# A change to a kernel

A Trainium2 kernel in raw Bass. Each change is traced through the code before it is run; then its result is given, and at the end why.

## The inputs

From the reference program:

~~~python
kernel_name = 'mk_hybrid_d1_jaxref_r4_37da21'
~~~

The reference program's inputs, by name, type and shape:

~~~text
L0_attn_a_x: float32 [2, 2048, 256]
L0_attn_a_Wqkv: float32 [256, 192]
L0_attn_a_Wout: float32 [64, 256]
L0_attn_a_bout: float32 [256]
L0_attn_b_Wq: float32 [256, 256]
L0_attn_b_bq: float32 [256]
L0_attn_b_Wk: float32 [256, 256]
L0_attn_b_bk: float32 [256]
L0_attn_b_Wv: float32 [256, 256]
L0_attn_b_bv: float32 [256]
L0_attn_b_Wo: float32 [256, 256]
L0_attn_b_bo: float32 [256]
L0_ffn_ln_gamma: float32 [256]
L0_ffn_ln_beta: float32 [256]
L0_ffn_abel_w: float32 [256, 256]
L0_ffn_abel_b: float32 [256]
L0_ffn_moe_gate_w: float32 [256, 8]
L0_ffn_moe_gate_b: float32 [8]
L0_ffn_ew1: float32 [8, 256, 512]
L0_ffn_eb1: float32 [8, 512]
L0_ffn_ew2: float32 [8, 512, 256]
L0_ffn_eb2: float32 [8, 256]
L0_ffn_gens: float32 [3, 256, 256]
L0_ffn_gc_w: float32 [512, 1]
L0_ffn_gc_b: float32 [1]
~~~

## The kernel

This version passes the check below. Parts that the changes do not touch are left out, as marked.

~~~python
from contextlib import ExitStack
import concourse.bass as bass
from concourse import mybir
F32, BF16, I32 = mybir.dt.float32, mybir.dt.bfloat16, mybir.dt.int32
ACT, ALU, AX = mybir.ActivationFunctionType, mybir.AluOpType, mybir.AxisListType
P = 128
EPS = 1e-5
BANK = 512
LOWEST = -3.0e38
def build(nc, d, out):
    B, N, C = d["L0_attn_a_x"].shape
    HD = d["L0_attn_a_Wout"].shape[0]
    E, _, H = d["L0_ffn_ew1"].shape
# ... lines 14 to 17 left out
    NT = T // P
    BT = N // P
    KC = C // P
    HC = H // P
    GT = BANK // P
    NG = NT // GT
    SLOTS = 2 * T // P + E - 1
    REGION = T + P
    CW = C + 2
    WORK = 7176
    ROUTE = 672
    QROW = 32
    ctx = ExitStack()
    with ctx:
        def sb(name, shape, dt=F32):
            return ctx.enter_context(nc.sbuf_tensor(name, shape, dt))
        taken = []
        def sem(name):
            taken.append(nc.alloc_semaphore(name))
            return taken[-1]
# ... lines 38 to 41 left out
        xs = sb("xs", [P, NT, C])
        xh = sb("xh", [P, NT, CW])
# ... lines 44 to 57 stand in the diff
        wvo = sb("wvo", [P, KC, C])
        qbias = sb("qbias", [P, KC])
        ident = sb("ident", [P, P])
        identb = sb("identb", [P, P], BF16)
        causal = sb("causal", [P, P], BF16)
        tri = sb("tri", [P, P], BF16)
        onesb = sb("onesb", [P, P], BF16)
        onesf = sb("onesf", [1, P])
# ... lines 66 to 72 left out
        ctxm = sb("ctxm", [HD + 1, B, C])
        wout = sb("wout", [HD, C])
        hmask = sb("hmask", [HD, HD])
        work = sb("work", [P, WORK])
        bank = ctx.enter_context(nc.psum_tensor("bank", [P, 8, BANK], F32))
        xg = nc.dram_tensor("slots_in", (E * REGION + P, CW), F32).ap()
        yg = nc.dram_tensor("results", (2 * T + 2 * P, CW), F32).ap()
        x_in = sem("x_in")
        class Arena:
            def __init__(self, flat):
                self.flat, self.at = flat, 0
            def take(self, *shape, dt=F32, rows=P):
                n = 1
                for s in shape:
                    n *= s
                w = n if dt in (F32, I32) else (n + 1) // 2
                v = self.flat[0:rows, self.at:self.at + w]
                self.at += w
                assert self.at <= self.flat.shape[1], self.at
                if dt != F32:
                    v = v.bitcast(dt)
                if len(shape) == 2:
                    v = v.rearrange("p (a b) -> p a b", a=shape[0])
                if len(shape) == 3:
                    v = v.rearrange("p (a b c) -> p a b c", a=shape[0], b=shape[1])
                return v
# ... lines 99 to 104 stand in the diff
            return bank[:, b:b + n, :].rearrange("p a b -> p (a b)")
        def copy(eng, o, i, scale=1.0):
# ... lines 107 to 132 stand in the diff
            gsum = a2.take(NROT * KC)
            gmx, gall = a2.take(1), a2.take(1)
            thr = a2.take(24)
            cmp = a2.take(24)
            sf, scf, scale = a2.take(1), a2.take(1), a2.take(1)
            sqi = a2.take(1, dt=I32)
            ki = a2.take(24, dt=I32)
            ei, bi = a2.take(E, dt=I32), a2.take(E, dt=I32)
            ti, ri, zi = a2.take(NT, dt=I32), a2.take(NT, dt=I32), a2.take(1, dt=I32)
            ji = a2.take(SLOTS, dt=I32)
            w_small, w_ew, w_gens, w_proj = sem("w_small"), sem("w_ew"), sem("w_gens"), sem("w_proj")
            zero_ok, zeroed = sem("zero_ok"), sem("blank_tile")
            consts, iotas, order = sem("consts"), sem("iotas"), sem("pool_order")
            bsel_ok, beta_mm, row_ok = sem("bsel_ok"), sem("beta_mm"), sem("row_ok")
            dve = sem("dve_order")
            g_mx, g_all, A_ok, AT_ps, AT_ok = sem("g_mx"), sem("g_all"), sem("A_ok"), sem("AT_ps"), sem("AT_ok")
# ... lines 149 to 155 stand in the diff
            with nc.Block() as block:
                @block.sync
                def _(sp):
                    one = lambda k: d[k].rearrange("(o n) -> o n", o=1)
                    colv = lambda k: d[k].rearrange("(c p) -> p c", p=P)
                    chunked = lambda k: d[k].rearrange("(c p) n -> p c n", p=P)
# ... lines 162 to 171 stand in the diff
                        sp.dma_start(o, i, allow_slow_non_contiguous=True).then_inc(w_small, 16)
                    for h in range(2):
# ... lines 174 to 179 stand in the diff
                    for c in range(HC):
                        sp.dma_start(ew2[:, c, :, :], d["L0_ffn_ew2"][:, c * P:(c + 1) * P, :].rearrange("e p h -> p e h")
                                     ).then_inc(w_ew, 16)
                    sp.wait_ge(zero_ok, 2)
                    sp.dma_start(xg[E * REGION:E * REGION + P, :], zero[:]).then_inc(zeroed, 16)
                    sp.wait_ge(zeroed, 16)
                @block.gpsimd
                def _(pool):
                    n = 0
                    def then(ins):
                        nonlocal n
                        n += 1
                        ins.then_inc(order, 1)
                        pool.wait_ge(order, n)
# ... lines 194 to 197 left out
                    select(ident[:], [[-1, P]], 0, 1, ALU.not_equal, 1.0).then_inc(consts, 1)
# ... lines 199 to 207 left out
                    select(causal[:], [[-1, P]], 0, 1, ALU.is_ge, LOWEST).then_inc(consts, 1)
# ... lines 209 to 216 left out
                    pool.memset(onesf[:], 1.0).then_inc(consts, 1)
# ... lines 218 to 230 left out
                def _(v):
                    n = 0
                    def then(ins):
                        nonlocal n
                        n += 1
                        ins.then_inc(dve, 1)
                        v.wait_ge(dve, n)
                    def parts(o, src, width, rows):
                        r, q = rem[0:rows, 0:width], p2[0:rows, 0:width]
                        then(v.tensor_copy(o[0:rows, :], src))
                        then(v.tensor_tensor(r, src, o[0:rows, :], ALU.subtract))
                        then(v.tensor_copy(q, r))
                        then(v.tensor_copy(o[QROW:QROW + rows, :], q))
                        then(v.tensor_tensor(r, r, q, ALU.subtract))
                        then(v.tensor_copy(o[2 * QROW:2 * QROW + rows, :], r))
# ... lines 246 to 259 left out
                    v.wait_ge(w_gens, 16)
# ... lines 261 to 271 left out
                    for m in range(NROT):
                        v.tensor_scalar(A[:, m], gens[:, m], scale, None, ALU.mult).then_inc(A_ok, 1)
                    v.wait_ge(A_ok, NROT)
                    v.wait_ge(consts, 2)
                    for m in range(NROT):
                        v.scalar_tensor_tensor(X[:, m], A[:, m], 1.0 / HORNER, eye, ALU.mult, ALU.add).then_inc(X_ok, 1)
                    for s, k in enumerate(range(HORNER - 1, 0, -1)):
                        for m in range(NROT):
                            v.wait_ge(horner_ps, NROT * s + m + 1)
                            v.scalar_tensor_tensor(X[:, m], bank[:, m, :].rearrange("p (c j) -> p c j", c=KC), 1.0 / k, eye,
                                                   ALU.mult, ALU.add).then_inc(X_ok, 1)
# ... lines 283 to 290 left out
                    v.wait_ge(rot_Y, 2)
                    v.tensor_copy(R, bank[:, 7, :].rearrange("p (c j) -> p c j", c=KC)).then_inc(rot_ok, 1)
# ... lines 293 to 316 stand in the diff
                    for o, k in zip(w4, "qkvo"):
                        act.dma_start(o, d[f"L0_attn_b_W{k}"].rearrange("(c p) n -> p c n", p=P)).then_inc(w_proj, 16)
                    for q in range(4):
                        ts = slice(q * NT // 4, (q + 1) * NT // 4)
# ... lines 321 to 323 left out
                    act.dma_start(wout[:], d["L0_attn_a_Wout"]).then_inc(x_in, 16)
                    for b in range(B):
                        act.dma_start(ctxm[HD:HD + 1, b, :], d["L0_attn_a_bout"].rearrange("(o n) -> o n", o=1)).then_inc(x_in, 16)
                    for m in range(NROT):
                        act.wait_ge(AT_ps, m + 1)
                        copy(act, AT[:, m], bank[:, m, :].rearrange("p (c j) -> p c j", c=KC)).then_inc(AT_ok, 1)
                    act.wait_ge(s_ok, 1)
                    s = act.value_load(sqi[0:1, 0:1], min_val=1, max_val=24)
                    with act.Fori(0, s) as i:
                        for m in range(NROT):
                            act.wait_ge(sq_T, i * NROT + (m + 1))
                            copy(act, AT[:, m], bank[:, m, :].rearrange("p (c j) -> p c j", c=KC)).then_inc(ET_ok, 1)
                    for q in range(2):
                        act.wait_ge(rot_T, q + 1)
                        copy(act, AT[:, 0], bank[:, 0, :].rearrange("p (c j) -> p c j", c=KC)).then_inc(rot_TS, 1)
                    act.wait_ge(at_ps, 1)
                    copy(act, wa[:], bank[:, 0, :].rearrange("p (c j) -> p c j", c=KC), C ** -0.5).then_inc(at_ok, 1)
                    act.wait_ge(at_ps, 2)
                    copy(act, woT, bank[:, 1, :].rearrange("p (c j) -> p c j", c=KC)).then_inc(at_ok, 1)
                    act.wait_ge(at_ps, 3)
# ... lines 344 to 354 stand in the diff
                        for kc in range(KC):
                            for ic in range(KC):
                                last = pe.transpose(bank[:, b, kc * C + ic * P:kc * C + (ic + 1) * P],
                                                    src[:, ic, kc * P:(kc + 1) * P], ident[:])
# ... lines 359 to 394 left out
                    pe.wait_ge(w_ew, 16 * (KC + HC))
                    pe.wait_ge(bsel_ok, 1)
                    for e in range(E):
                        for c in range(KC):
# ... lines 399 to 408 stand in the diff
                    product(0, wq, wk).then_inc(at_ps, 1)
                    transposed(1, wo, 0).then_inc(at_ps, 1)
# ... lines 411 to 414 left out
                    for j in range(KC):
                        for c in range(KC):
                            last = pe.matmul(bank[:, 6, j:j + 1], wk[:, c, j * P:(j + 1) * P], bqc[:, c:c + 1],
                                             start=(j == 0 and c == 0), stop=(c == KC - 1), skip_group_check=True)
# ... lines 419 to 421 left out
                    for c in range(KC):
                        last = pe.transpose(bank[:, 0, c * E:(c + 1) * E], eb2s[:, c * P:(c + 1) * P], ident[0:E, 0:E])
                    last.then_inc(eb2_T, 1)
                    pe.wait_ge(eb2_TS, 1)
# ... lines 426 to 449 stand in the diff
        class Norm:
            def __init__(self, name, arena):
                self.st = [arena.take(GT, 6) for _ in range(2)]
                self.sum = [arena.take(GT) for _ in range(2)]
                self.dif, self.m2, self.var = arena.take(GT), arena.take(GT), arena.take(GT)
                self.arg = [arena.take(2, GT) for _ in range(2)]
                self.root = [arena.take(2, GT) for _ in range(2)]
                self.stats_ok, self.sums_ok = sem(name + "_stats"), sem(name + "_sums")
                self.var_ok, self.arg_ok, self.root_ok = sem(name + "_var"), sem(name + "_arg"), sem(name + "_root")
            def statistics(self, v, n, tiles):
                u = n % 2
                st, dif, m2, var = self.st[u], self.dif, self.m2, self.var
                for t in range(GT):
                    v.bn_stats(st[:, t, :], tiles[:, t, :]).then_inc(self.stats_ok, 1)
# ... lines 464 to 466 left out
                v.tensor_tensor(m2, st[:, :, 2], st[:, :, 5], ALU.add).then_inc(self.sums_ok, 1)
                v.wait_ge(self.sums_ok, 3 * (n + 1))
                v.scalar_tensor_tensor(dif, dif, 0.25, dif, ALU.mult, ALU.mult).then_inc(self.var_ok, 1)
                v.wait_ge(self.var_ok, 2 * n + 1)
                v.scalar_tensor_tensor(var, m2, 1.0 / C, dif, ALU.mult, ALU.add).then_inc(self.var_ok, 1)
                v.wait_ge(self.var_ok, 2 * n + 2)
                v.tensor_scalar(self.arg[u][:, 0, :], var, EPS, None, ALU.add).then_inc(self.arg_ok, 1)
                v.tensor_scalar(self.arg[u][:, 1, :], var, 1.0 + EPS, EPS * EPS, ALU.mult, ALU.add).then_inc(self.arg_ok, 1)
# ... lines 475 to 488 left out
        def context():
            a = Arena(flat(ab))
            ln = [a.take(GT, C) for _ in range(2)]
            lnT = [a.take(KC, BANK) for _ in range(2)]
            vs = [a.take(GT, HD) for _ in range(2)]
# ... lines 494 to 496 left out
            cm = [a.take(HD, rows=HD) for _ in range(B)]
            nrm = Norm("a", a)
            nb_ok, ln_ok, lnT_ps, lnT_ok = sem("a_nb"), sem("a_ln"), sem("a_lnT_ps"), sem("a_lnT")
            kvq_ps, vq_ok, kmax_ok, ksh_ok = sem("a_kvq_ps"), sem("a_vq"), sem("a_kmax"), sem("a_kshift")
# ... lines 501 to 506 stand in the diff
                    pool.memset(work[HD:HD + 1, 0:T], 1.0).then_inc(ones_ok, 1)
                    pool.wait_ge(ones_ok, 1)
                    for g in range(NG):
                        nrm.roots(pool, g)
                @block.vector
                def _(v):
                    v.wait_ge(x_in, 16 * 8)
                    for g in range(NG + 1):
                        if g < NG:
# ... lines 516 to 522 left out
                            for t in range(GT):
                                v.tensor_scalar(ln[u][:, t, :], xs[:, g * GT + t, :], nrm.root[u][:, 0, t:t + 1],
                                                nb[u][:, t:t + 1], ALU.mult, ALU.add).then_inc(ln_ok, 1)
                        if g >= 1:
# ... lines 527 to 533 left out
                            after(v, ctx_ps, h - 1)
# ... lines 535 to 537 left out
                            v.tensor_reduce(ksum, ks[u], AX.X, ALU.add).then_inc(ksum_ok, 1)
                            v.wait_ge(ksum_ok, 2 * h + 1)
# ... lines 540 to 556 stand in the diff
                            after(act, ctx_ps, h - 1)
                            copy(act, qT[0:HD, h * BANK:(h + 1) * BANK], bank[0:HD, 5, :]).then_inc(vq_ok, 1)
# ... lines 559 to 579 stand in the diff
                            after(pe, ksh_ok, h)
                            after(pe, vq_ok, 2 * h)
                            for t in range(GT):
                                for c in range(KC):
                                    pe.matmul(bank[:, 4, t * 2 * HD:(t + 1) * 2 * HD], lnT[u][:, c, t * P:(t + 1) * P],
                                              wqkv[:, c, HD:3 * HD], start=(c == 0), stop=(c == KC - 1))
                            for c in range(KC):
# ... lines 587 to 605 stand in the diff
            nrm = Norm(f"f{r}", a)
            nb = [a.take(2, GT) for _ in range(2)]
# ... lines 608 to 619 stand in the diff
            cmpn, cmpt, weight = rt.take(E, NT), rt.take(SLOTS, E - 1), rt.take(SLOTS, E - 1)
            tf, row, used = rt.take(SLOTS), rt.take(SLOTS), rt.take(SLOTS)
# ... lines 622 to 625 left out
            x = Arena(flat(xh))
            xr = [x.take(CW) for _ in range(RING)]
            xrT = [x.take(KC, P) for _ in range(2)]
            hid = [x.take(H) for _ in range(2)]
            hidT = [x.take(HC, P) for _ in range(2)]
            yr = [x.take(CW) for _ in range(RING)]
            junk = x.take(C)
            back = [x.take(1, dt=I32) for _ in range(RING)]
            cb = Arena(flat(xh))
# ... lines 635 to 641 stand in the diff
            tails_ok, padded, texp_ok, scat = s("tails"), s("padded"), s("texp"), s("scattered")
            x_ld = [s(f"x_loaded{k}") for k in range(RING)]
# ... lines 644 to 647 left out
            z_ok, ez_ok, gate_ok, y2_ok, xab_ok, y1_ok, x2_ok, o_st = (
                s("z"), s("ez"), s("gate"), s("y2"), s("xab"), s("y1"), s("x2"), s("stored"))
# ... lines 650 to 655 stand in the diff
                    step(j, j % RING, j // RING)
                with eng.Fori(0, TURNS) as i:
# ... lines 658 to 665 left out
            with nc.Block() as block:
                @block.vector
                def _(v):
                    n = 0
                    def then(ins):
                        nonlocal n
                        n += 1
                        ins.then_inc(dve, 1)
                        v.wait_ge(dve, n)
# ... lines 675 to 682 left out
                    def normalise(g):
# ... lines 684 to 691 left out
                        for t in range(GT):
                            v.tensor_scalar(xh[:, g * GT + t, 0:C], xs[:, g * GT + t, :], nrm.root[u][:, 1, t:t + 1],
                                            nb[u][:, 1, t:t + 1], ALU.mult, ALU.add).then_inc(xh_ok, 1)
                    eb = eidx[:].unsqueeze(1).to_broadcast([P, GT, E])
                    def best(src, m, i, onehot):
                        then(v.tensor_reduce(m, src, AX.X, ALU.max))
                        then(v.tensor_tensor(eq, src, cols(m, E), ALU.is_ge))
                        then(v.tensor_tensor(cand, eq, eb, ALU.mult))
# ... lines 700 to 713 stand in the diff
                        then(v.tensor_reduce(csum, cnt[g % 2].rearrange("p t e -> p e t"), AX.X, ALU.add))
                        v.tensor_tensor(run[(g + 1) % 2], run[g % 2], csum, ALU.add).then_inc(run_ok, 1)
# ... lines 716 to 722 stand in the diff
                        then(v.tensor_reduce(posf, mine, AX.X, ALU.add))
                        v.tensor_copy(slot[:, :, tiles(g)], posf).then_inc(slot_ok, 1)
                    then(v.memset(run[0], 0.0))
                    statistics(0)
                    for g in range(NG + 2):
# ... lines 728 to 755 left out
                    v.tensor_copy(trow, row).then_inc(texp_ok, 1)
# ... lines 757 to 791 left out
                    v.wait_ge(gelu_ok, NG)
# ... lines 793 to 801 left out
                    def large(g, t, dense):
# ... lines 803 to 808 left out
                        else:
                            v.wait_ge(y2_ok, i + 1)
                            v.scalar_tensor_tensor(q[:, t, 0, 0:C], q[:, t, 0, 0:C], gw2[g % 2][:, t, 0:1], q[:, t, 1, 0:C],
                                                   ALU.mult, ALU.add).then_inc(y1_ok, 1)
                    for g in range(NG + 1):
                        u = g % 2
                        if g < NG:
# ... lines 816 to 836 left out
                            v.tensor_tensor(gw2[u], wts[:, tiles(g), :], cols(gate[u], 2), ALU.mult).then_inc(gate_ok, 1)
                            v.tensor_tensor(shut[u], z[u], gate[u], ALU.mult).then_inc(gate_ok, 1)
# ... lines 839 to 850 left out
                def _(pool):
                    nrm.roots(pool, 0)
                    for g in range(NG + 2):
                        if g + 1 < NG:
                            nrm.roots(pool, g + 1)
                        if g >= 2:
                            pool.wait_ge(rows_ok, 2 * (g - 1))
                            pool.wait_ge(slot_ok, g - 1)
                            for t in range((g - 2) * GT, (g - 1) * GT):
                                for k in range(2):
                                    pool.indirect_dma_start(out=xg, out_offset=bass.IndirectOffsetOnAxis(ap=slot[:, k, t:t + 1], axis=0),
                                                            in_=xh[:, t, :], in_offset=None).then_inc(scat, 16)
# ... lines 863 to 869 left out
                def _(sp):
                    sp.wait_ge(tails_ok, 1)
                    for e in range(E):
                        at = sp.value_load(tails[0:1, e:e + 1], min_val=e * REGION, max_val=e * REGION + T)
                        sp.dma_start(xg[bass.ds(at, P), :], zero[:]).then_inc(padded, 16)
                    sp.wait_ge(texp_ok, 2)
                    sp.wait_ge(padded, 16 * E)
                    sp.wait_ge(scat, 16 * 2 * NT)
                    def fetch(j, k):
                        at = sp.value_load(trow[0:1, j:j + 1] if isinstance(j, int) else trow[0:1, bass.ds(j, 1)],
                                           min_val=0, max_val=E * REGION)
                        sp.dma_start(xr[k % RING], xg[bass.ds(at, P), :]).then_inc(x_ld[k % RING], 16)
                    def step(j, k, turn):
                        if not isinstance(j, int) or j + RING < SLOTS:
                            sp.wait_ge(back_ok, j + 1)
# ... lines 885 to 888 left out
                    sp.wait_ge(y_st, 16 * SLOTS)
                    y = yg[0:2 * T, :].rearrange("(t p k) c -> p t (k c)", p=P, k=2)
                    for g in range(NG):
                        after(sp, x2_ok, g - RING + 1)
                        sp.dma_start(res[g % RING].rearrange("p t k c -> p t (k c)"), y[:, tiles(g), :]).then_inc(y_ld[g % RING], 16)
                    if r == 1:
                        o = out.rearrange("b (n p) c -> p (b n) c", p=P)
                        for g in range(NG):
                            sp.wait_ge(x2_ok, g + 1)
                            sp.dma_start(o[:, tiles(g), :], xs[:, tiles(g), :]).then_inc(o_st, 16)
                        sp.wait_ge(o_st, 16 * NG)
                @block.scalar
                def _(act):
                    for g in range(NG + 1):
                        if g < NG:
                            act.wait_ge(xT_ps, g + 1)
                            after(act, ab_ps, g - 1)
                            copy(act, xT[g % 2].rearrange("p c n -> p (c n)"), psum(2, 2)).then_inc(xT_ok, 1)
                            act.wait_ge(xh_ok, GT * (g + 1))
                            for t in range(GT):
                                act.activation(xs[:, g * GT + t, :], xs[:, g * GT + t, :], ACT.Identity, scale=c1[g % 2][:, t:t + 1],
# ... lines 910 to 916 stand in the diff
                    def copy_y(j, k, turn):
                        act.wait_ge(dn_ps, j + 1)
                        after(act, y_st, 16 * (j - RING + 1))
                        copy(act, yr[k % RING][:, 0:C], bank[:, 6 + k % 2, 0:C]).then_inc(y_ok, 1)
                    def step(j, k, turn):
                        act.wait_ge(up_ps, j + 1)
                        after(act, hidT_ps, j - 1)
                        act.activation(hid[k % 2], bank[:, 2 + k % 2, :], ACT.Gelu).then_inc(hid_ok, 1)
# ... lines 925 to 939 left out
                def _(pe):
                    def attend(g):
                        after(pe, x1_ok, 2 * g)
                        for t in range(GT):
                            last = pe.matmul(bank[:, t // 2, (t % 2) * C:(t % 2 + 1) * C],
# ... lines 945 to 971 stand in the diff
                        for t in range(GT - 1):
                            m = GT - 1 - t
                            last = pe.matmul(o[:, t + 1:, :], onesb[:], cnt[g % 2][:, t:t + 1, :].to_broadcast([P, m, E]),
                                             start=False, stop=(t == GT - 2), skip_group_check=True)
# ... lines 976 to 979 left out
                    for g in range(NG + 2):
                        if g >= 2:
                            rank(g - 2)
                        if g < NG:
                            pe.wait_ge(xh_ok, GT * (g + 1))
                            after(pe, xT_ok, g)
                            for c in range(KC):
                                for t in range(GT):
                                    last = pe.transpose(bank[:, 2 + c, t * P:(t + 1) * P], xh[:, g * GT + t, c * P:(c + 1) * P],
# ... lines 989 to 1000 stand in the diff
                        return pe.value_load(texp[0:1, j:j + 1] if isinstance(j, int) else texp[0:1, bass.ds(j, 1)],
                                             min_val=0, max_val=E - 1)
                    def turn_x(j, k, turn):
                        pe.wait_ge(x_ld[k % RING], turn * 16 + 16)
                        after(pe, xrT_ok, j - 1)
                        for c in range(KC):
                            last = pe.transpose(bank[:, k % 2, c * P:(c + 1) * P], xr[k % RING][:, c * P:(c + 1) * P], ident[:])
# ... lines 1008 to 1040 left out
        def attention():
            a = Arena(flat(xh))
            lnT, qpT = a.take(KC, N), a.take(KC, N)
            a2 = Arena(flat(ab))
# ... lines 1045 to 1047 left out
            ln = [w.take(GT, C) for _ in range(2)]
# ... lines 1049 to 1052 left out
            nb_ok, ln_ok, lnT_ps, lnT_ok = sem("b_nb"), sem("b_ln"), sem("b_lnT_ps"), sem("b_lnT")
            qv_ps, q_ok, v_ok = sem("b_qv_ps"), sem("b_q"), sem("b_v")
            sc_ps, max_ok, exp_ok = sem("b_sc_ps"), sem("b_max"), sem("b_exp")
            pT_ps, pT_ok, pv_ok, inv_ok, x3_ok = sem("b_pT_ps"), sem("b_pT"), sem("b_pv"), sem("b_inv"), sem("b_x3")
            GB = NG // B
# ... lines 1058 to 1063 left out
            with nc.Block() as block:
# ... lines 1065 to 1069 left out
                def _(v):
                    for b in range(B):
                        for g in range(b * GB, (b + 1) * GB):
# ... lines 1073 to 1075 left out
                            v.scalar_tensor_tensor(nb[u], nrm.sum[u], -0.5, nrm.root[u][:, 0, :], ALU.mult, ALU.mult).then_inc(nb_ok, 1)
                            v.wait_ge(nb_ok, g + 1)
                            after(v, lnT_ps, g - 1)
                            for t in range(GT):
                                v.tensor_scalar(ln[u][:, t, :], xs[:, g * GT + t, :], nrm.root[u][:, 0, t:t + 1],
                                                nb[u][:, t:t + 1], ALU.mult, ALU.add).then_inc(ln_ok, 1)
                        for i in range(BT + 1):
                            n = b * BT + i
                            if i < BT:
                                v.wait_ge(sc_ps, n + 1)
                                v.tensor_reduce(nmax[:, i:i + 1], psum(0, 4)[:, 0:(i + 1) * P], AX.X, ALU.max, negate=True).then_inc(max_ok, 1)
                            if i >= 1:
# ... lines 1088 to 1091 left out
                                v.scalar_tensor_tensor(xs[:, n - 1, :], bank[:, 6 + (n - 1) % 2, 0:C], rinv[:, i - 1:i], xs[:, n - 1, :],
                                                       ALU.mult, ALU.add).then_inc(x3_ok, 1)
                @block.scalar
                def _(act):
                    for b in range(B):
                        after(act, pv_ok, weighed(b * BT))
                        for g in range(b * GB, (b + 1) * GB + 1):
                            l = g - b * GB
                            if l < GB:
                                act.wait_ge(lnT_ps, g + 1)
                                copy(act, lnT[:, :, l * BANK:(l + 1) * BANK], bank[:, 0:2, :]).then_inc(lnT_ok, 1)
                            if l >= 1:
# ... lines 1104 to 1107 left out
                                copy(act, val[:, (l - 1) * GT:l * GT, :].rearrange("p t c -> p (t c)"), psum(4, 2)).then_inc(v_ok, 1)
                        for i in range(BT + 1):
                            n = b * BT + i
                            if i >= 1:
                                for c in range((i - 1) // GT + 1):
# ... lines 1113 to 1116 left out
                                    copy(act, pT[k % 2][:, 0:wd], bank[:, 4 + k % 2, 0:wd]).then_inc(pT_ok, 1)
# ... lines 1118 to 1123 left out
                def _(pe):
                    def scores(b, i):
                        n = b * BT + i
                        if i == 0:
                            pe.wait_ge(q_ok, KC * GB * (b + 1))
                            pe.wait_ge(v_ok, GB * (b + 1))
# ... lines 1130 to 1161 left out
                    for b in range(B):
                        for g in range(b * GB, (b + 1) * GB + 1):
# ... lines 1164 to 1174 left out
                            if l >= 1:
                                h, m = g - 1, l - 1
                                pe.wait_ge(lnT_ok, h + 1)
# ... lines 1178 to 1222 left out
~~~

## The check

Each version is built for the chip and then run in the instruction-level simulator with its race detector on. The run must end, and the outputs must be finite and agree with the reference within bounds. A version can fail by a data race, a semaphore race, a deadlock, NaN or inf, wrong values, a read of memory that it has not written, or a refusal by the build. The simulator fills memory that was never written with NaN and refuses most reads of bytes that still belong to an earlier tile. The race detector takes semaphore waits and drains, with what follows from them, as order. Queue order serves between TensorE's matmuls and transposes, except in the row-tile case below; on another engine it does not order a compute instruction's write after an earlier compute instruction's read, whatever the distance. It also counts as data races, when nothing orders them, two engines on one PSUM bank and 32-partition quadrant, reads included; two matmuls from different row tiles of one tiling mode into one bank and quadrant; and two Pool instructions in which different Q7 cores both read or both write the same 16 partitions, the cores being counted from each operand's start partition. A wait on an engine's compute instruction covers its earlier compute instructions. Most reads of SBUF or PSUM bytes last written under another tensor's name are refused, padding included.

## Change 1, to the kernel above

~~~diff
--- before.py
+++ after.py
@@ -44,14 +44,12 @@
         ab = sb("ab", [P, NT, C])
         ew1 = sb("ew1", [P, KC, E, H])
         ew2 = sb("ew2", [P, HC, E, C])
-        abw = sb("abw", [P, KC, C])
-        gw = sb("gw", [P, KC, E])
+        abw = sb("abw", [P, KC, C + E])
         gcw = sb("gcw", [P, 2, C])
         gcb = sb("gcb", [P, 1])
-        gateb = sb("gateb", [1, E])
         eb1p = sb("eb1p", [2 * QROW + E, H], BF16)
         eb2p = sb("eb2p", [2 * QROW + E, C], BF16)
-        abbp = sb("abbp", [2 * QROW + 1, C], BF16)
+        abbp = sb("abbp", [2 * QROW + 1, C + E], BF16)
         vbp = sb("vbp", [2 * QROW + 1, C], BF16)
         sel = sb("sel", [2 * QROW + E, E, P], BF16)
         wa = sb("wa", [P, KC, C])
@@ -99,6 +97,7 @@
         def flat(t):
             return t[:].rearrange("p a b -> p (a b)")
         wqkv = flat(ab)[:, NT * C - KC * 3 * HD:].rearrange("p (c n) -> p c n", c=KC)
+        R = flat(xh)[:, 0:KC * C].rearrange("p (c j) -> p c j", c=KC)
         def cols(view, bc):
             return view.unsqueeze(len(view.shape)).to_broadcast(list(view.shape) + [bc])
         def psum(b, n=1):
@@ -107,26 +106,25 @@
             return eng.activation(o, i, ACT.Copy, scale=scale)
         def weights():
             a = Arena(flat(xh))
+            a.take(KC, C)
             gens = a.take(NROT, KC, C)
             A = a.take(NROT, KC, C)
             AT = a.take(NROT, KC, C)
             X = a.take(NROT, KC, C)
             eye = a.take(KC, C)
-            R = a.take(KC, C)
             w = work[:]
             a2 = Arena(w)
             a3 = Arena(flat(ab)[:, NT * C // 2:])
             w4 = [a3.take(KC, C) for _ in range(4)]
             woT = a2.take(KC, C)
-            ew2T = [a2.take(KC, H) for _ in range(2)]
             bsel = a2.take(KC, E * E)
             gam, bet = a2.take(KC), a2.take(KC)
             bqc, bvc = a2.take(KC), a2.take(KC)
             eb2s = a2.take(C, rows=E)
             eb2T = a2.take(KC, E)
             eb1s = a2.take(H, rows=E)
-            row = a.take(3, C, rows=1)
-            grow = a2.take(E, rows=1)
+            row = a2.take(2, C, rows=1)
+            frow = a2.take(C + E, rows=1)
             rem = a2.take(H, rows=E)
             rem2 = a2.take(C, rows=E)
             p2 = a2.take(H, rows=E, dt=BF16)
@@ -149,7 +147,6 @@
             horner_ps, X_ok, s_ok = sem("horner_ps"), sem("X_ok"), sem("s_ok")
             sq_T, ET_ok, sq_Y = sem("sq_T"), sem("ET_ok"), sem("sq_Y")
             rot_T, rot_TS, rot_Y, rot_ok = sem("rot_T"), sem("rot_TS"), sem("rot_Y"), sem("rot_ok")
-            fold_T, fold_TS, fold_Y, fold_ok = sem("fold_T"), sem("fold_TS"), sem("fold_Y"), sem("fold_ok")
             eb2_T, eb2_TS, eb2_Y = sem("eb2_T"), sem("eb2_TS"), sem("eb2_Y")
             at_ps, at_ok, vb_ok = sem("at_ps"), sem("at_ok"), sem("vb_ok")
             HORNER = 10
@@ -162,10 +159,10 @@
                     small = [
                         (gam, colv("L0_ffn_ln_gamma")), (bet, colv("L0_ffn_ln_beta")),
                         (bqc, colv("L0_attn_b_bq")), (bvc, colv("L0_attn_b_bv")),
-                        (abw[:], chunked("L0_ffn_abel_w")), (gw[:], chunked("L0_ffn_moe_gate_w")),
+                        (abw[:, :, 0:C], chunked("L0_ffn_abel_w")), (abw[:, :, C:], chunked("L0_ffn_moe_gate_w")),
                         (eb1s, d["L0_ffn_eb1"]), (eb2s, d["L0_ffn_eb2"]),
-                        (row[:, 0, :], one("L0_ffn_abel_b")), (row[:, 1, :], one("L0_attn_b_bo")),
-                        (grow, one("L0_ffn_moe_gate_b")),
+                        (frow[:, 0:C], one("L0_ffn_abel_b")), (row[:, 0, :], one("L0_attn_b_bo")),
+                        (frow[:, C:], one("L0_ffn_moe_gate_b")),
                     ]
                     assert len(small) == 11
                     for o, i in small:
@@ -174,6 +171,7 @@
                         sp.dma_start(gcw[:, h, :], d["L0_ffn_gc_w"][(1 - h) * C:(2 - h) * C, :].rearrange("n o -> (o n)")
                                      .partition_broadcast(P)).then_inc(w_small, 16)
                     sp.dma_start(gcb[:], d["L0_ffn_gc_b"].partition_broadcast(P)).then_inc(w_small, 16)
+                    sp.wait_ge(w_gens, 16)
                     for c in range(KC):
                         sp.dma_start(ew1[:, c, :, :], d["L0_ffn_ew1"][:, c * P:(c + 1) * P, :].rearrange("e p h -> p e h")
                                      ).then_inc(w_ew, 16)
@@ -293,24 +291,19 @@
                     v.wait_ge(consts, 12)
                     v.wait_ge(beta_mm, 1)
                     then(v.tensor_tensor(eb1s, eb1s, bank[0:E, 3, :], ALU.add))
-                    then(v.tensor_tensor(row[:, 0, :], row[:, 0, :], bank[0:1, 4, 0:C], ALU.add))
-                    then(v.tensor_tensor(gateb[:], grow, bank[0:1, 4, C:C + E], ALU.add))
+                    then(v.tensor_tensor(frow, frow, bank[0:1, 4, 0:C + E], ALU.add))
                     parts(eb1p, eb1s, H, E)
-                    parts(abbp, row[:, 0, :], C, 1)
+                    parts(abbp, frow, C + E, 1)
                     for c in range(KC):
                         v.tensor_scalar(ew1[:, c], ew1[:, c], gam[:, c:c + 1], None, ALU.mult)
                         v.tensor_scalar(abw[:, c], abw[:, c], gam[:, c:c + 1], None, ALU.mult)
-                        v.tensor_scalar(gw[:, c], gw[:, c], gam[:, c:c + 1], None, ALU.mult)
                     v.wait_ge(at_ps, 4)
-                    then(v.tensor_tensor(row[:, 2, :], row[:, 1, :], bank[0:1, 5, 0:C], ALU.add))
-                    parts(vbp, row[:, 2, :], C, 1)
+                    then(v.tensor_tensor(row[:, 1, :], row[:, 0, :], bank[0:1, 5, 0:C], ALU.add))
+                    parts(vbp, row[:, 1, :], C, 1)
                     v.tensor_scalar(qbias[:], bank[:, 6, 0:KC], C ** -0.5, None, ALU.mult).then_inc(vb_ok, 1)
                     v.wait_ge(eb2_Y, 1)
                     then(v.tensor_copy(rem2[0:E, :], bank[0:E, 2, 0:C]))
                     parts(eb2p, rem2[0:E, :], C, E)
-                    for e in range(E):
-                        v.wait_ge(fold_Y, e + 1)
-                        v.tensor_copy(ew2[:, :, e, :], psum(6, 2).rearrange("p (h c) -> p h c", h=HC)).then_inc(fold_ok, 1)
                 @block.scalar
                 def _(act):
                     act.dma_start(gens, d["L0_ffn_gens"].rearrange("m (c p) j -> p m c j", p=P)).then_inc(w_gens, 16)
@@ -344,11 +337,6 @@
                     copy(act, wvo[:], bank[:, 2, :].rearrange("p (c j) -> p c j", c=KC)).then_inc(at_ok, 1)
                     act.wait_ge(eb2_T, 1)
                     copy(act, eb2T, bank[:, 0, 0:KC * E].rearrange("p (c e) -> p c e", c=KC)).then_inc(eb2_TS, 1)
-                    for e in range(E):
-                        act.wait_ge(fold_T, e + 1)
-                        if e >= 2:
-                            act.wait_ge(fold_Y, e - 1)
-                        copy(act, ew2T[e % 2], psum(4, 2).rearrange("p (c h) -> p c h", c=KC)).then_inc(fold_TS, 1)
                 @block.tensor
                 def _(pe):
                     def transposed(b, src, m):
@@ -399,10 +387,7 @@
                             pe.matmul(bank[0:E, 3, :], bsel[:, c, e * E:(e + 1) * E], ew1[:, c, e, :],
                                       start=(e == 0 and c == 0), stop=(e == E - 1 and c == KC - 1))
                     for c in range(KC):
-                        pe.matmul(bank[0:1, 4, 0:C], bet[:, c:c + 1], abw[:, c, :], start=(c == 0), stop=(c == KC - 1))
-                    for c in range(KC):
-                        last = pe.matmul(bank[0:1, 4, C:C + E], bet[:, c:c + 1], gw[:, c, :],
-                                         start=False, stop=(c == KC - 1), skip_group_check=True)
+                        last = pe.matmul(bank[0:1, 4, 0:C + E], bet[:, c:c + 1], abw[:, c, :], start=(c == 0), stop=(c == KC - 1))
                     last.then_inc(beta_mm, 1)
                     pe.wait_ge(w_proj, 16 * 4)
                     wq, wk, wv, wo = w4
@@ -426,24 +411,6 @@
                     for c in range(KC):
                         last = pe.matmul(bank[0:E, 2, 0:C], eb2T[:, c, :], R[:, c, :], start=(c == 0), stop=(c == KC - 1))
                     last.then_inc(eb2_Y, 1)
-                    pe.wait_ge(vb_ok, 1)
-                    for e in range(E + 1):
-                        if e < E:
-                            pe.wait_ge(fold_TS, e)
-                            for c in range(KC):
-                                for h in range(HC):
-                                    last = pe.transpose(bank[:, 4 + c, h * P:(h + 1) * P], ew2[:, h, e, c * P:(c + 1) * P], ident[:])
-                            last.then_inc(fold_T, 1)
-                        if e >= 1:
-                            pe.wait_ge(fold_TS, e)
-                            if e >= 2:
-                                pe.wait_ge(fold_ok, e - 1)
-                            y = psum(6, 2).rearrange("p (h c) -> p h c", h=HC)
-                            for h in range(HC):
-                                for c in range(KC):
-                                    last = pe.matmul(y[:, h, :], ew2T[(e - 1) % 2][:, c, h * P:(h + 1) * P], R[:, c, :],
-                                                     start=(c == 0), stop=(c == KC - 1))
-                            last.then_inc(fold_Y, 1)
         def after(eng, semaphore, value):
             if not isinstance(value, int) or value >= 1:
                 eng.wait_ge(semaphore, value)
@@ -501,6 +468,13 @@
             kexp_ok, ksum_ok, k_ok, ctx_ps = sem("a_kexp"), sem("a_ksum"), sem("a_k"), sem("a_ctx_ps")
             cm_ok, m_ps, ones_ok, m_ok = sem("a_cm"), sem("a_m_ps"), sem("a_ones"), sem("a_m")
             GB = NG // B
+            fa = Arena(flat(xh)[:, KC * C:])
+            HH = HC // 2
+            ew2T = [fa.take(KC, HH * P) for _ in range(2)]
+            fold_T, fold_TS, fold_Y, fold_ok = sem("fold_T"), sem("fold_TS"), sem("fold_Y"), sem("fold_ok")
+            half = lambda n: (n // 2, slice(n % 2 * HH, (n % 2 + 1) * HH))
+            FY = (3, 7)
+            assert 2 * E == 2 * NG
             with nc.Block() as block:
                 @block.gpsimd
                 def _(pool):
@@ -540,17 +514,28 @@
                             v.reciprocal(ksum, ksum).then_inc(ksum_ok, 1)
                             v.wait_ge(ksum_ok, 2 * h + 2)
                             v.tensor_tensor(ks[u], ks[u], cols(ksum, DH), ALU.mult).then_inc(k_ok, 1)
+                    v.wait_ge(ctx_ps, NG)
                     for b in range(B):
-                        v.wait_ge(ctx_ps, GB * (b + 1))
-                        v.tensor_tensor(cm[b], bank[0:HD, 6 + b, 0:HD], hmask[:], ALU.mult).then_inc(cm_ok, 1)
+                        v.tensor_tensor(cm[b], bank[0:HD, 6, b * HD:(b + 1) * HD], hmask[:], ALU.mult).then_inc(cm_ok, 1)
                 @block.scalar
                 def _(act):
+                    def turn(n):
+                        act.wait_ge(fold_T, n + 1)
+                        after(act, fold_Y, n - 1)
+                        copy(act, ew2T[n % 2].rearrange("p c h -> p (c h)"), bank[:, 2, :]).then_inc(fold_TS, 1)
+                    def folded(n):
+                        e, hs = half(n)
+                        act.wait_ge(fold_Y, n + 1)
+                        copy(act, ew2[:, hs, e, :], bank[:, FY[n % 2], :].rearrange("p (h c) -> p h c", h=HH)).then_inc(fold_ok, 1)
                     for g in range(NG + 1):
                         if g < NG:
                             u = g % 2
                             act.wait_ge(lnT_ps, g + 1)
                             after(act, kvq_ps, g - 1)
-                            copy(act, lnT[u].rearrange("p c n -> p (c n)"), psum(2 * u, 2)).then_inc(lnT_ok, 1)
+                            copy(act, lnT[u].rearrange("p c n -> p (c n)"), psum(0, 2)).then_inc(lnT_ok, 1)
+                            turn(2 * g)
+                        if g >= 1:
+                            folded(2 * g - 1)
                         if g >= 1:
                             h, u = g - 1, (g - 1) % 2
                             act.wait_ge(kvq_ps, h + 1)
@@ -559,21 +544,41 @@
                             act.wait_ge(ksh_ok, h + 1)
                             copy(act, vs[u], bank[:, 4, :].rearrange("p (t x) -> p t x", t=GT)[:, :, HD:2 * HD]).then_inc(vq_ok, 1)
                             act.activation(ks[u], ks[u], ACT.Exp).then_inc(kexp_ok, 1)
+                        if g < NG:
+                            folded(2 * g)
+                            turn(2 * g + 1)
                     for b in range(B):
                         act.wait_ge(m_ps, b + 1)
-                        copy(act, ctxm[0:HD, b, :], bank[0:HD, 2 * b, 0:C], HD ** -0.5).then_inc(m_ok, 1)
+                        copy(act, ctxm[0:HD, b, :], bank[0:HD, b, 0:C], HD ** -0.5).then_inc(m_ok, 1)
                 @block.tensor
                 def _(pe):
+                    def turn(n):
+                        e, hs = half(n)
+                        after(pe, fold_TS, n)
+                        for c in range(KC):
+                            for h in range(HH):
+                                last = pe.transpose(bank[:, 2, (c * HH + h) * P:(c * HH + h + 1) * P],
+                                                    ew2[:, hs.start + h, e, c * P:(c + 1) * P], ident[:])
+                        last.then_inc(fold_T, 1)
+                    def fold(n):
+                        pe.wait_ge(fold_TS, n + 1)
+                        after(pe, fold_ok, n - 1)
+                        for h in range(HH):
+                            for c in range(KC):
+                                last = pe.matmul(bank[:, FY[n % 2], h * C:(h + 1) * C], ew2T[n % 2][:, c, h * P:(h + 1) * P],
+                                                 R[:, c, :], start=(c == 0), stop=(c == KC - 1))
+                        last.then_inc(fold_Y, 1)
                     for g in range(NG + 2):
                         if g < NG:
                             u = g % 2
                             pe.wait_ge(ln_ok, GT * (g + 1))
-                            after(pe, lnT_ok, g - 1)
+                            after(pe, lnT_ok, g)
                             for c in range(KC):
                                 for t in range(GT):
-                                    last = pe.transpose(bank[:, 2 * u + c, t * P:(t + 1) * P], ln[u][:, t, c * P:(c + 1) * P],
+                                    last = pe.transpose(bank[:, c, t * P:(t + 1) * P], ln[u][:, t, c * P:(c + 1) * P],
                                                         ident[:])
                             last.then_inc(lnT_ps, 1)
+                            turn(2 * g)
                         if 1 <= g <= NG:
                             h, u = g - 1, (g - 1) % 2
                             pe.wait_ge(lnT_ok, h + 1)
@@ -587,19 +592,24 @@
                                 last = pe.matmul(bank[0:HD, 5, :], wqkv[:, c, 0:HD], lnT[u][:, c, :],
                                                  start=(c == 0), stop=(c == KC - 1))
                             last.then_inc(kvq_ps, 1)
+                        if g < NG:
+                            fold(2 * g)
+                            turn(2 * g + 1)
                         if g >= 2:
                             h, u = g - 2, (g - 2) % 2
                             b = h // GB
                             pe.wait_ge(k_ok, h + 1)
                             pe.wait_ge(vq_ok, 2 * (h + 1))
                             for t in range(GT):
-                                last = pe.matmul(bank[0:HD, 6 + b, 0:HD], vs[u][:, t, :],
+                                last = pe.matmul(bank[0:HD, 6, b * HD:(b + 1) * HD], vs[u][:, t, :],
                                                  ks[u].rearrange("p (t h) e -> p t (h e)", t=GT)[:, t, :],
-                                                 start=(h % GB == 0 and t == 0), stop=(h % GB == GB - 1 and t == GT - 1))
+                                                 start=(h % GB == 0 and t == 0), stop=(h % GB == GB - 1 and t == GT - 1), skip_group_check=True)
                             last.then_inc(ctx_ps, 1)
+                        if g < NG:
+                            fold(2 * g + 1)
                     for b in range(B):
                         pe.wait_ge(cm_ok, b + 1)
-                        pe.matmul(bank[0:HD, 2 * b, 0:C], cm[b], wout[:], start=True, stop=True).then_inc(m_ps, 1)
+                        pe.matmul(bank[0:HD, b, 0:C], cm[b], wout[:], start=True, stop=True).then_inc(m_ps, 1)
         def mixture(r):
             a = Arena(work[:, T:WORK - ROUTE])
             xT = [a.take(KC, BANK) for _ in range(2)]
@@ -608,12 +618,13 @@
             c1 = [a.take(GT) for _ in range(2)]
             m1, m2, i1, i2 = (a.take(GT) for _ in range(4))
             posf = a.take(2, GT)
-            mine, l2 = a.take(2, GT, E), a.take(GT, E)
+            mine = a.take(2, GT, E)
             eq, cand = mine[:, 0], mine[:, 1]
             cnt = [a.take(GT, E, dt=BF16) for _ in range(2)]
             csum = a.take(E)
             run = [a.take(E, dt=BF16) for _ in range(2)]
             pos = a.take(GT, E)
+            lg = [a.take(GT, E) for _ in range(2)]
             rt = Arena(work[:, 0:T])
             ones, total = rt.take(NT), rt.take(E)
             ntile, tincl, ends = rt.take(E), rt.take(E), rt.take(E)
@@ -635,7 +646,7 @@
             res = [cb.take(GT, 2 * CW).rearrange("p t (k c) -> p t k c", k=2) for _ in range(RING)]
             s = lambda name: sem(f"m{r}_" + name)
             att_ps, x1_ok, nb_ok, xh_ok, res_ok = s("att_ps"), s("x1"), s("nb"), s("xh"), s("res")
-            xT_ps, xT_ok, lg_ps, ab_ps, gelu_ok = s("xT_ps"), s("xT"), s("logits_ps"), s("dense_ps"), s("gelu")
+            xT_ps, xT_ok, ab_ps, gelu_ok, lg_ok = s("xT_ps"), s("xT"), s("dense_ps"), s("gelu"), s("logits")
             dve, cnt_ok, rank_ps, pos_ok, slot_ok, rows_ok = (s("order"), s("cnt"), s("rank_ps"), s("pos"), s("slot"), s("rows"))
             run_ok, d_ok, ed_ok, tot_ps = s("run"), s("d"), s("ed"), s("tot_ps")
             zab_ok = s("zab")
@@ -650,6 +661,7 @@
             FIRST = 2 * RING - 1
             TURNS = (SLOTS - 1 - FIRST) // RING
             TAIL = FIRST + TURNS * RING
+            ranks = bank[:, 4, C + E:C + E + GT * E].rearrange("p (t e) -> p t e", t=GT)
             tiles = lambda g: slice(g * GT, (g + 1) * GT)
             def over_tiles(eng, step, each=None):
                 for j in range(FIRST):
@@ -700,14 +712,14 @@
                         then(v.tensor_reduce(i, cand, AX.X, ALU.min))
                         then(v.tensor_tensor(onehot, eb, cols(i, E), ALU.is_equal))
                     def choose(g):
-                        logits = bank[:, 6, 0:GT * E].rearrange("p (t e) -> p t e", t=GT)
+                        logits = lg[g % 2]
                         oh1, oh2 = oh[:, 0, tiles(g), :], oh[:, 1, tiles(g), :]
-                        v.wait_ge(lg_ps, g + 1)
+                        v.wait_ge(lg_ok, g + 1)
                         best(logits, m1, i1, oh1)
                         v.tensor_copy(xh[:, tiles(g), C], token[:, tiles(g)]).then_inc(rows_ok, 1)
                         v.tensor_scalar(xh[:, tiles(g), C + 1], i1, float(E), None, ALU.add).then_inc(rows_ok, 1)
-                        then(v.scalar_tensor_tensor(l2, oh1, LOWEST, logits, ALU.mult, ALU.add))
-                        best(l2, m2, i2, oh2)
+                        then(v.scalar_tensor_tensor(logits, oh1, LOWEST, logits, ALU.mult, ALU.add))
+                        best(logits, m2, i2, oh2)
                         v.tensor_tensor(cnt[g % 2], oh1, oh2, ALU.add).then_inc(cnt_ok, 1)
                         v.tensor_tensor(dtop[:, tiles(g)], m2, m1, ALU.subtract).then_inc(d_ok, 1)
                         v.wait_ge(cnt_ok, g + 1)
@@ -716,7 +728,7 @@
                         v.wait_ge(run_ok, g + 1)
                     def locate(g):
                         v.wait_ge(rank_ps, g + 1)
-                        v.tensor_tensor(pos, bank[:, 7, 0:GT * E].rearrange("p (t e) -> p t e", t=GT),
+                        v.tensor_tensor(pos, ranks,
                                         ebase[:].unsqueeze(1).to_broadcast([P, GT, E]), ALU.add).then_inc(pos_ok, 1)
                         v.wait_ge(pos_ok, g + 1)
                         then(v.tensor_tensor(mine, oh[:, :, tiles(g), :], pos.unsqueeze(1).to_broadcast([P, 2, GT, E]), ALU.mult))
@@ -910,7 +922,9 @@
                                                bias=nb[g % 2][:, 0, t:t + 1]).then_inc(res_ok, 1)
                         if g >= 1:
                             act.wait_ge(ab_ps, g)
-                            act.activation(ab[:, tiles(g - 1), :].rearrange("p t c -> p (t c)"), psum(4, 2), ACT.Gelu
+                            after(act, cnt_ok, g - 2)
+                            copy(act, lg[(g - 1) % 2], bank[:, 4:4 + GT, C:C + E]).then_inc(lg_ok, 1)
+                            act.activation(ab[:, tiles(g - 1), :], bank[:, 4:4 + GT, 0:C], ACT.Gelu
                                            ).then_inc(gelu_ok, 1)
                     act.wait_ge(d_ok, NG)
                     act.activation(dtop, dtop, ACT.Exp).then_inc(ed_ok, 1)
@@ -945,27 +959,20 @@
                                              qT[:, (g * GT + t) * P:(g * GT + t + 1) * P], ctxm[:, g * B // NG, :],
                                              start=True, stop=True)
                         last.then_inc(att_ps, 1)
-                    def logits(g):
+                    def dense(g):
                         pe.wait_ge(xT_ok, g + 1)
-                        after(pe, cnt_ok, g)
+                        after(pe, gelu_ok, g)
+                        after(pe, pos_ok, g)
                         for t in range(GT):
-                            o = bank[:, 6, t * E:(t + 1) * E]
-                            for c in range(KC):
-                                pe.matmul(o, xT[g % 2][:, c, t * P:(t + 1) * P], gw[:, c, :], start=(c == 0), stop=False)
-                            last = pe.matmul(o, onesf[:], gateb[:], start=False, stop=True)
-                        last.then_inc(lg_ps, 1)
-                    def dense(g):
-                        after(pe, gelu_ok, g)
-                        for t in range(GT):
-                            o = bank[:, 4 + t // 2, (t % 2) * C:(t % 2 + 1) * C]
+                            o = bank[:, 4 + t, 0:C + E]
                             for c in range(KC):
                                 pe.matmul(o, xT[g % 2][:, c, t * P:(t + 1) * P], abw[:, c, :], start=(c == 0), stop=False)
                             last = pe.matmul(o, onesb[0:2 * QROW + 1, :], abbp[:], start=False, stop=True)
                         last.then_inc(ab_ps, 1)
                     def rank(g):
                         pe.wait_ge(cnt_ok, g + 1)
-                        after(pe, pos_ok, g)
-                        o = bank[:, 7, 0:GT * E].rearrange("p (t e) -> p t e", t=GT)
+                        pe.wait_ge(gelu_ok, g + 1)
+                        o = ranks
                         pe.matmul(o, tri[:], cnt[g % 2], start=True, stop=False, skip_group_check=True)
                         pe.matmul(o, onesb[:], run[g % 2].unsqueeze(1).to_broadcast([P, GT, E]), start=False, stop=False,
                                   skip_group_check=True)
@@ -989,12 +996,11 @@
                                                         ident[:])
                             last.then_inc(xT_ps, 1)
                         if 1 <= g <= NG:
-                            logits(g - 1)
-                        if 1 <= g <= NG:
                             dense(g - 1)
                         if r == 0 and g + 2 < NG:
                             attend(g + 2)
                     pe.wait_ge(run_ok, NG)
+                    pe.wait_ge(gelu_ok, NG)
                     pe.matmul(bank[:, 6, 0:E], onesb[:], run[NG % 2], start=True, stop=True).then_inc(tot_ps, 1)
                     pe.wait_ge(texp_ok, 1)
                     def expert(j):
~~~

### Trace

1. The diff in order, taking C=256, KC=2, H=512, HC=4 from the bank shapes, and E=NG from the new assert.
 - Buffers: `gw` and `gateb` merge into `abw` [P,KC,C+E], `frow` and `abbp` [65,C+E].
 - `R` becomes a fixed view of `xh` words 0..511; `weights` reserves that space with `a.take(KC, C)`.
 - `weights` loses the expert fold, its semaphores and the `vb_ok` wait; `sp` gains a `w_gens` wait.
 - `context` gains the fold in halves: banks 2, 3 and 7, `ew2T` at `xh[512:1536]`. The lnT banks become 0–1, the context sums share bank 6, and the m product goes to bank `b`.
 - `mixture`: `l2` is replaced by two `lg` buffers; `dense` makes 264 columns in banks 4–7; `ranks` sits in bank 4 behind column C+E; `lg_ok` replaces `lg_ps`, with new `gelu_ok`, `pos_ok` and `cnt_ok` waits.

2. Small loads. The list still has 11 entries, with two DMAs each for `abw` and `frow`, to disjoint columns. `frow` is [1,264]; `parts(abbp, frow, C + E, 1)` uses `rem[0:1,0:264]`, inside width H=512. The beta matmul writes `bank[0:1, 4, 0:264]`, and `tensor_tensor(frow, frow, bank[0:1, 4, 0:C + E])` matches. `abw` is scaled only after `beta_mm`, so PE has read it. `row` now has indices 0 and 1, both used consistently. The zero fill of `abbp`'s padding rows is in left-out lines.

3. `sp.wait_ge(w_gens, 16)`: the only increment is Activation's gens DMA, its first instruction. It has no dependence on SP, so there is no cycle.

4. Does `R` survive until the context? `R` is outside gens, A, AT, X and eye, since the arena skips 512 words. `fa` starts at `KC*C`, and the context's own arena is in `ab`. `R` was written under `xh`'s name and is read under it. The removed `pe.wait_ge(vb_ok, 1)` protected banks 4–7 from the fold's writes; those writes have left that block.

5. Fold shapes. `turn` writes (c·2+h)·128 up to 512 columns of bank 2, one full bank. `ew2T` is [2,256], the same order when flattened. `fold` writes h·256, 512 columns, and its K chunks c match `R[:, c, :]`. n=0 gives e=0, hs 0:2; n=1 gives 2:4; n=15, with E=8, gives e=7, 2:4. Each half reads only its own rows of `ew2`, and the copy-back waits `fold_Y` n+1, behind the transposes of that half.

6. Fold hazards. Bank 2: PE turn(n) waits `fold_TS` n, so copy n-1 has read it. `ew2T[n%2]`: Activation turn(n) waits `fold_Y` n-1, which is fold(n-2). Bank FY[n%2]: fold(n) waits `fold_ok` n-1, the copy of n-2. Banks 3 and 7 have no other user in the printed code.

7. Does the interleaving lock?
 - PE at g: lnT(g), turn(2g), kvq(g-1), fold(2g), turn(2g+1), ctx(g-2), fold(2g+1).
 - Activation at g: lnT(g), turn(2g), folded(2g-1), kvq work for g-1, folded(2g), turn(2g+1).
 - g=0: PE turn(0) is free; Activation copies it (TS=1); fold(0) gives Y=1; turn(1) needs TS 1; Activation folded(0), then turn(1) gives TS=2; fold(1) passes.
 - g=3: turn(6) needs TS 6, from Activation's turn(5) at the end of g=2. Activation folded(5) needs Y 6, PE's last act at g=2. kvq(2) precedes fold(6), so Activation's `kvq_ps` wait for 3 is met. ctx(1) needs work of Activation's g=2. fold(7) needs TS 8 and ok 6; Activation gives ok 6 by folded(5).
 - g=NG=8: Activation folded(15) needs Y 16, issued by PE at g=7. It closes.

8. Banks 0–1: PE lnT(g) waits `lnT_ok` g, so copy g-1 is finished. `lnT[u]` still waits `kvq_ps` g-1. Bank 6: b=1's first matmul uses start=True after b=0's sums are complete. The Trainium skill's PSUM page says this clears bits, not data, so b=0's columns stand. Vector reads bank 6 only after `ctx_ps` NG. The m product in banks 0 and 1 follows `cm_ok`, and PE had already passed `lnT_ok` NG, so Activation has finished with both banks.

9. Space in the mixture arena, with E=8, T=4096: 7176-672-4096 = 2408 words. xT 2048; Norm 48+8+12+16+16=100 (2148); nb 16 (2164); c1 8 (2172); m1..i2 16 (2188); posf 8 (2196); mine 64 (2260); cnt 32 (2292); csum 8 (2300); run 8 (2308); pos 32 (2340); lg 64 (2404). It fits by 4 words, 16 bytes; the assert holds.

10. Dense and rank in bank 4. Dense tile t writes `bank[:, 4 + t, 0:264]`; ranks take 264..295. Both use start=True in one bank, so can one clear the other mid-group? PE issues groups one after another, each complete, so only data under readers matters. At iteration g, rank(g-2) waits `gelu_ok` g-1: dense(g-2) is read. dense(g-1) waits `pos_ok` g-1: rank(g-2) has been read by Vector. g=2: rank(0) needs gelu 1, dense(1) needs pos 1. g=9 with NG=8: rank(7) needs gelu 8. The old `pos_ok` wait in rank is covered, because dense(g-2) one iteration earlier waited `pos_ok` g-2.

11. Collisions there. Activation reads banks 4–7 only after `ab_ps`; Vector reads bank 4 after `rank_ps`, itself after gelu. So Activation and Vector do not meet in bank 4: the next dense needs `pos_ok`. `gelu_ok` also covers the earlier `lg` copy on Activation. The total in bank 6 now waits `gelu_ok` NG, after the last reader.

12. `lg`. Activation's copy for g-1 waits `cnt_ok` g-2, meaning choose(g-3), the last user of that buffer, is past every read and its in-place masking. The first `cnt` add follows `best(logits, m2, ...)`, whose steps go through `then`. The copy is [P,4,8] from four banks into [P,4,8]; the gelu is [P,4,256] both sides. Vector waits `lg_ok` before reading.

13. Mixture deadlock? rank(g-2) needs gelu g-1, in Activation's iteration g-1, which needs `xT_ps` g and `ab_ps` g-1, both issued by PE before. dense(g-1) needs locate(g-2). choose(g-1) needs dense(g-1). This closes if Vector runs locate(g-2) before choose(g-1); if it ran them in the other order, choose(1) would wait for dense(1) and dense(1) for locate(0). The deciding Vector loop body after `for g in range(NG + 2):` is left out. No printed line shows the bad order.

14. Values. The gate bias moves from an fp32 ones matmul to three bf16 parts, value plus two residues, as `abel_b` already does. The in-place mask `oh1*LOWEST + logits` is elementwise, so it equals the old `l2`. Column C+e of `abw` is gate weight e scaled by gamma, as before.

15. Weighing: no printed line shows a fault. The riskiest new access is ranks sharing bank 4 with dense; it is closed by `after(pe, pos_ok, g)` and `pe.wait_ge(gelu_ok, g + 1)`. The remaining risk is the unseen order of locate and choose, which would be a deadlock. The forecast is a pass.

Verdict before the run: it passes the check (chance of passing: 77 in 100).

### Result

The version passed the check.

## Why change 1 passed

A near version failed with a data race:

~~~text
PsumBankConflict: PSUM bank conflict (core 0): PE WRITE(bank) and the earlier DVE READ(bank) both use PSUM bank 4, partitions 0-31, and nothing orders them: the earlier instruction is DVE instruction #364 and engine PE is only synchronized with DVE instructions through #363.
Prior Instruction I-1732 : DVE TensorTensor wait:S[m0_rank_ps]>=1 out=[dt.float32@work_set+6404:[[7176, 128], [1, 32]]] in=[dt.float32@bank_set+2312:[[4096, 128], [1, 32]], dt.float32@ebase_set:[[8, 128], [0, 4], [1, 8]]] op=AluOpType.add  update:S[m0_pos]++1
[cut]
~~~

From that version to this one:

~~~diff
--- before.py
+++ after.py
@@ -963,5 +963,5 @@
                         pe.wait_ge(xT_ok, g + 1)
                         after(pe, gelu_ok, g)
-                        after(pe, pos_ok, g - 1)
+                        after(pe, pos_ok, g)
                         for t in range(GT):
                             o = bank[:, 4 + t, 0:C + E]
~~~

The riskiest place is PSUM bank 4. `dense` writes its tile 0 to columns 0 to 263, while `ranks` starts at `C + E` = 264 in the same bank. Vector's `locate` reads those ranks as `dense` comes round again. Disjoint columns do not help: the Trainium skill's PSUM page and the check both count two engines on one bank and 32-partition quadrant as a conflict.

At loop index i, PE issues `rank(i-2)` and then `dense(i-1)`. With `after(pe, pos_ok, g)`, `dense(i-1)` waits for `pos_ok` i-1. That is the increment of `locate(i-2)`, the reader of the ranks just made.

The near version waited for `g - 1`, one `locate` short. Its message shows exactly this: the DVE read at `bank_set+2312` = 4·512 + 264, which updates `m0_pos`, is instruction #364, and PE is synchronized only through #363. The message does not print the PE instruction; it is likely `dense`'s tile 0.

In the other direction, `pe.wait_ge(gelu_ok, g + 1)` in `rank` makes Activation finish `dense(g)`'s output before ranks are written.

On a chip. No chip run of this version is shown, and a pass in the simulator leaves that open.

The trace in hindsight. The forecast was right. Steps 10 and 11 decide it: step 10 pairs `dense(g-1)` with `pos_ok` g-1 and `rank(g-2)` with `gelu_ok` g-1, and both counts hold. The message also confirms step 9: `work_set+6404` = 4096 + 2308, the offset where that sum puts `pos`.

Step 6: "Banks 3 and 7 have no other user in the printed code" is false. The weights block reads `bank[:, 7, :]` and the experts read `bank[:, 2 + k % 2, :]`; the claim holds for the printed context code only.

Step 13 rested on the left-out Vector loop; the pass settles that its order of `locate` and `choose` does not deadlock. Step 2 left the zero fill of `abbp`'s padding open; the pass shows no refused read there.

To carry over. When two results that different engines read are packed into disjoint columns of one PSUM bank, check that each result's writes wait for the other result's latest reader, and count the semaphore to that very trip, since one trip short, where nothing else orders the pair, is already a bank conflict.
